# A change to a kernel

A Trainium2 kernel in Tile for eight cores. Each change is traced through the code before it is run; then its result is given, and at the end why.

## The inputs

From the reference program:

~~~python
kernel_name = 'mk_vit_tower_d1_tok_img768_r4_924ded'
~~~

The reference program's inputs, by name, type and shape, before any split over the cores:

~~~text
x: bfloat16 [8, 3, 128, 128]
L0_tok_gamma: bfloat16 [3840]
L0_tok_beta: bfloat16 [3840]
L0_tok_W: bfloat16 [3840, 192]
L0_tok_b: bfloat16 [192]
L0_attn_W_in: bfloat16 [902, 192]
L0_attn_conv_w: bfloat16 [512, 1, 4]
L0_attn_conv_b: bfloat16 [512]
L0_attn_dt_bias: bfloat16 [6]
L0_attn_A_log: bfloat16 [6]
L0_attn_D_param: bfloat16 [6]
L0_attn_norm_w: bfloat16 [384]
L0_attn_W_out: bfloat16 [192, 384]
L0_ffn_Ws: bfloat16 [192, 9]
L0_ffn_bs: bfloat16 [9]
L0_ffn_W1: bfloat16 [9, 192, 768]
L0_ffn_b1: bfloat16 [9, 768]
L0_ffn_W2: bfloat16 [9, 768, 192]
L0_ffn_b2: bfloat16 [9, 192]
~~~

## The kernel

This version passes the check below.

~~~python
from concourse import mybir, bass
import contextlib
F32 = mybir.dt.float32
BF = mybir.dt.bfloat16
U32 = mybir.dt.uint32
AF = mybir.ActivationFunctionType
OP = mybir.AluOpType
AX = mybir.AxisListType
ET = mybir.EngineType
def input_shard_spec():
    return {"x": (("core_a", "core_b", "hbm"), None, None, None)}
def bc(ap, axis, n):
    a = ap.unsqueeze(axis)
    shape = list(a.shape)
    shape[axis] = n
    return a.broadcast_to(shape)
def kernel(tc, ins, outs):
    nc = tc.nc
    ins = {k: v[tuple([slice(None)] * len(v.shape))] for k, v in ins.items()}
    x = ins["x"]
    out = outs[0][:, :, :]
    EPS = 1e-5
    es = contextlib.ExitStack()
    with es:
        cp = es.enter_context(tc.sbuf_pool(name="const", bufs=1))
        wk = es.enter_context(tc.sbuf_pool(name="work", bufs=1))
        ps = es.enter_context(tc.psum_pool(name="ps", bufs=1))
        es.enter_context(tc.manual_schedule(engines={ET.PE, ET.Activation, ET.SP, ET.DVE, ET.Pool}))
        mm, act, dve, pool, sp_q = nc.tensor.matmul, nc.scalar, nc.vector, nc.gpsimd, nc.sync
        def sb(shape, dt, name, p=wk):
            return p.tile(shape, dt, name=name)
        def zero(eng, ap2d):
            eng.memset(ap2d.bitcast(U32), 0)
        pa = ps.tile([128, 512], F32, name="pa")
        pb = ps.tile([128, 512], F32, name="pb")
        pc = ps.tile([128, 512], F32, name="pc")
        pd = ps.tile([128, 512], F32, name="pd")
        px_pool = contextlib.ExitStack()
        pxp = px_pool.enter_context(tc.psum_pool(name="pxp", bufs=1))
        pX = pxp.tile([128, 4, 2, 256], F32, name="pX")
        Xa = sb([128, 3, 3, 128], BF, "Xa")
        Xb = sb([128, 2, 3, 128], BF, "Xb")
        Wz = sb([128, 3, 192], BF, "Wz", cp)
        Wx = sb([128, 4, 192], BF, "Wx", cp)
        cwr = sb([128, 2048], BF, "cwr", cp)
        cwB = sb([128, 4, 512], BF, "cwB", cp)
        WxT0 = sb([128, 512], BF, "WxT0", cp)
        WxT1 = sb([64, 512], BF, "WxT1", cp)
        Wt = sb([128, 30, 192], BF, "Wt", cp)
        gb = sb([128, 2, 30], BF, "gb", cp)
        Wo = sb([128, 384], BF, "Wo", cp)
        Wo2 = sb([64, 384], BF, "Wo2", cp)
        w1a = sb([128, 9, 768], BF, "w1a", cp)
        w1b = sb([65, 9, 768], BF, "w1b", cp)
        w2 = sb([128, 9, 6, 192], BF, "w2", cp)
        Wdt = sb([6, 192], BF, "Wdt", cp)
        trow = sb([66, 192], BF, "trow", cp)
        WcT0 = sb([128, 4, 512], BF, "WcT0", cp)
        WcT1 = sb([65, 4, 512], BF, "WcT1", cp)
        WzT0 = sb([128, 384], BF, "WzT0", cp)
        WzT1 = sb([65, 384], BF, "WzT1", cp)
        WdtT0 = sb([128, 6], BF, "WdtT0", cp)
        WdtT1 = sb([65, 6], BF, "WdtT1", cp)
        Alog = sb([128, 6], BF, "Alog", cp)
        Dp = sb([128, 6], BF, "Dp", cp)
        nw = sb([128, 384], BF, "nw", cp)
        Ws0 = sb([128, 9], BF, "Ws0", cp)
        Ws1 = sb([65, 9], BF, "Ws1", cp)
        b2 = sb([9, 192], BF, "b2", cp)
        Win = ins["L0_attn_W_in"]
        W1, W2 = ins["L0_ffn_W1"], ins["L0_ffn_W2"]
        KC = [0, 6, 12, 18, 23, 27, 30]
        def tokrows(t, width, c0, cn):
            return bass.AP(t.tensor, t.offset + c0, [[30 * width, 8], [240 * width, 16], [1, cn]])
        xh = x[0].rearrange("c h w -> h c w")
        zz = sb([128, 512], BF, "zz", cp)
        ones = sb([128, 132], BF, "ones", cp)
        zero(dve, zz[:])
        dve.memset(ones[:], 1.0)
        dve.memset(Xa[:, 1, :, 0:1], 0.0)
        dve.memset(Xa[:, 2, :, 127:128], 0.0)
        sp_q.dma_start(out=Xa[:, 0], in_=xh)
        act.preload_act_table_set("natural_log_exp_and_others")
        act.dma_start(out=cwr[0:128:32, :], in_=ins["L0_attn_conv_w"].rearrange("c o k -> o (c k)").broadcast_to([4, 2048]))
        for i in range(6):
            if i == 0:
                sp_q.dma_start(out=Wx[:], in_=Win[384:896, :].rearrange("(p j) m -> p j m", j=4))
            sp_q.dma_start(out=Wt[:, KC[i]:KC[i + 1], :], in_=tokrows(ins["L0_tok_W"], 192, KC[i] * 192, (KC[i + 1] - KC[i]) * 192))
        sp_q.dma_start(out=Wz[:], in_=Win[0:384, :].rearrange("(p j) m -> p j m", j=3))
        sp_q.dma_start(out=Wo[:], in_=ins["L0_attn_W_out"][0:128, :])
        sp_q.dma_start(out=Wo2[:], in_=ins["L0_attn_W_out"][128:192, :])
        for e0 in range(0, 9, 3):
            sp_q.dma_start(out=w1a[:, e0:e0 + 3, :], in_=W1[e0:e0 + 3, 0:128, :].rearrange("e d f -> d e f"))
            sp_q.dma_start(out=w1b[0:64, e0:e0 + 3, :], in_=W1[e0:e0 + 3, 128:192, :].rearrange("e d f -> d e f"))
            if e0 == 0:
                sp_q.dma_start(out=Ws0[:], in_=ins["L0_ffn_Ws"][0:128, :])
                sp_q.dma_start(out=Ws1[0:64, :], in_=ins["L0_ffn_Ws"][128:192, :])
                sp_q.dma_start(out=Ws1[64:65, :], in_=ins["L0_ffn_bs"].unsqueeze(0))
                sp_q.dma_start(out=b2[:], in_=ins["L0_ffn_b2"])
                sp_q.dma_start(out=w1b[64:65, :, :], in_=ins["L0_ffn_b1"].unsqueeze(0))
        for e in range(9):
            sp_q.dma_start(out=w2[:, e].rearrange("p (a i) d -> p a (i d)", i=2), in_=W2[e].rearrange("(a p i) d -> p a (i d)", a=3, i=2))
        act.dma_start(out=gb[:, 0], in_=tokrows(ins["L0_tok_gamma"], 1, 0, 30))
        act.dma_start(out=gb[:, 1], in_=tokrows(ins["L0_tok_beta"], 1, 0, 30))
        dve.memset(trow[64:66, :], 0.0)
        Xq = sb([128, 3, 128], BF, "Xq")
        def asel(o, i, pattern, base, cm, cmp, fill=0.0):
            pool.affine_select(out=o, in_=i, pattern=pattern, base=base, channel_multiplier=cm, compare_op=cmp, fill=fill)
        def warm(n, N=512, o=None):
            for _ in range(n):
                mm((pc if o is None else o)[:, 0:N], lhsT=zz[:, 0:128], rhs=zz[:, 0:N], start=True, stop=True)
        warm(4)
        warm(1, 256)
        def taps(k, o):
            mm(o[:], lhsT=ones[32 * k:32 * k + 1, 0:128], rhs=cwr[32 * k:32 * k + 1, k:2048:4], start=True, stop=True, tile_position=(32 * k, 0))
        identP = sb([128, 132], BF, "identP", cp)
        ident = identP[:, 2:130]
        xG = sb([128, 30, 64], BF, "xG")
        onef = sb([128, 8], F32, "onef", cp)
        mk = sb([128, 2, 8], F32, "mk", cp)
        mkb = sb([128, 2, 8], BF, "mkb", cp)
        mt = sb([128, 2, 8], F32, "mt", cp)
        own = mk[:, 1]
        pool.memset(onef[:], 1.0)
        asel(identP[:], ones[:], [[-1, 132]], 2, 1, OP.is_equal)
        for d, o in enumerate([pc, pd]):
            mm(o[:, 0:384], lhsT=identP[:, 1 + 2 * d:129 + 2 * d], rhs=Xa[:, 0].rearrange("p c w -> p (c w)"), start=True, stop=True)
        act.copy(Xb[:, 0].rearrange("p c w -> p (c w)"), pc[:, 0:384])
        asel(own, onef[:], [[-16, 8]], 0, 1, OP.is_ge)
        asel(own, own, [[16, 8]], 15, -1, OP.is_ge)
        asel(mt[:, 0], onef[:], [[-16, 8]], 1, 1, OP.is_ge)
        asel(mt[:, 0], mt[:, 0], [[16, 8]], 14, -1, OP.is_ge)
        asel(mt[:, 1], onef[:], [[-16, 8]], -1, 1, OP.is_ge)
        asel(mt[:, 1], mt[:, 1], [[16, 8]], 16, -1, OP.is_ge)
        pool.memset(xG[:].bitcast(U32)[:, :, 1:32], 0)
        pool.dma_start(out=Wdt[:], in_=Win[896:902, :])
        pool.dma_start(out=trow[65:66, :], in_=ins["L0_tok_b"].unsqueeze(0))
        pool.dma_start(out=WdtT1[64:65, :], in_=ins["L0_attn_dt_bias"].unsqueeze(0))
        pool.dma_start(out=WcT1[64:65, :, :], in_=bc(ins["L0_attn_conv_b"].unsqueeze(0), 1, 4))
        pool.dma_start(out=Alog[:], in_=ins["L0_attn_A_log"].partition_broadcast(128))
        pool.dma_start(out=nw[:], in_=ins["L0_attn_norm_w"].partition_broadcast(128))
        pool.dma_start(out=Dp[:], in_=ins["L0_attn_D_param"].partition_broadcast(128))
        uT0 = sb([128, 67], BF, "uT0")
        uT1 = sb([65, 67], BF, "uT1")
        vT0 = sb([128, 64], BF, "vT0")
        vT1 = sb([65, 64], BF, "vT1")
        pool.memset(uT0[:, 0:3], 0.0)
        pool.memset(uT1[0:64, 0:3], 0.0)
        pool.memset(uT1[64:65, :], 0.25)
        zero(pool, WzT1[64:65, :])
        pool.memset(vT1[64:65, :], 1.0)
        J = sb([128, 32], BF, "J", cp)
        T = sb([128, 2, 240], BF, "T", cp)
        zero(dve, T[:].rearrange("p a m -> p (a m)"))
        onec = sb([128, 1], F32, "onec", cp)
        epst = sb([64, 1], F32, "epst", cp)
        st = sb([64, 2], BF, "st")
        xT = sb([128, 30, 64], BF, "xT")
        dve.memset(onec[:], 1.0)
        dve.memset(epst[:], EPS)
        dve.tensor_tensor(J[:], ident[:, 0:32], ident[:, 32:64], OP.add)
        dve.tensor_tensor(J[:], J[:], ident[:, 64:96], OP.add)
        dve.tensor_tensor(T[:, :, 112:128], J[:].rearrange("p (a h) -> p a h", a=2), ident[:, 96:128].rearrange("p (a h) -> p a h", a=2), OP.add)
        dve.tensor_copy(Xa[:, 1, :, 1:128], Xa[:, 0, :, 0:127])
        dve.tensor_copy(Xa[:, 2, :, 0:127], Xa[:, 0, :, 1:128])
        dve.tensor_tensor(Xq[:], Xa[:, 0], Xa[:, 0], OP.mult)
        dve.tensor_tensor(mkb[:, 1], mt[:, 0], mt[:, 1], OP.add)
        dve.tensor_copy(mkb[:, 0], own)
        dve.tensor_tensor(mk[:, 0], own, mkb[:, 1], OP.add)
        dve.tensor_copy(Xb[:, 1].rearrange("p c w -> p (c w)"), pd[:, 0:384])
        def patch(X, c0, n, a):
            ps0 = X[:].ap[0][0]
            for i in range(2):
                for c in range(4):
                    for g in range(4):
                        bb = X[32 * g:32 * g + 32, 0, 0, 0:1]
                        mov = bass.AP(bb.tensor, bb.offset + 4 * c + 2 * i, [[ps0, 32], [128, n], [1, 2], [16, 8]])
                        mm(pX[32 * c:32 * c + 32, g, a, c0 * 16:(c0 + n) * 16], lhsT=T[32 * g:32 * g + 32, a, 112 - 16 * i:144 - 16 * i], rhs=mov, start=(i == 0), stop=(i == 1), tile_position=(32 * g, 32 * c))
        pS = pX[:, 0, :, 240:256].rearrange("p d (f t) -> p d f t", f=2)
        Lk = sb([128, 2, 2, 8, 8], F32, "Lk")
        patch(Xa, 0, 9, 0)
        patch(Xa, 0, 9, 1)
        act.copy(xG[:, :, 0:2], gb[:].rearrange("p t k -> p k t"))
        pxt0 = pa[:, 0:256].bitcast(BF)
        pxt1 = pc[0:64, 0:256].bitcast(BF)
        for j in range(4):
            nc.tensor.transpose(pxt0[:, j * 128:(j + 1) * 128], Wx[:, j, 0:128], ident)
        act.copy(WxT0[:].rearrange("m (p j) -> m j p", j=4), pxt0.rearrange("m (j p) -> m j p", j=4))
        patch(Xb, 9, 6, 0)
        patch(Xb, 9, 6, 1)
        for d, src in enumerate([Xa[:, 0], Xq[:]]):
            for c in range(3):
                mm(pS[:, d].rearrange("p f t -> p (f t)"), lhsT=src[:, c, :], rhs=mkb[:].rearrange("p f t -> p (f t)"), start=(c == 0), stop=(c == 2))
        for j in range(4):
            nc.tensor.transpose(pxt1[:, j * 128:(j + 1) * 128], Wx[:, j, 128:192], ident)
        act.copy(WxT1[:].rearrange("m (p j) -> m j p", j=4), pxt1.rearrange("m (j p) -> m j p", j=4))
        taps(1, pd)
        act.copy(cwB[:, 1], pd[:])
        e2 = sb([64, 1], F32, "e2")
        nmu = sb([64, 1], F32, "nmu")
        nvar = sb([64, 1], F32, "nvar")
        lnv = sb([64, 1], F32, "lnv")
        rstd0 = sb([64, 1], F32, "rstd0")
        ev0 = sb([64, 1], F32, "ev0")
        pXv = pX[:].rearrange("p g a c -> p (g a) c")[:, :, 0:240].rearrange("p r (k b w) -> p b k r w", b=2, w=8)
        P = pa[0:64, 256:448]
        def evac(k0, k1):
            if k0 < 15 < k1:
                evac(k0, 15)
                evac(15, k1)
                return
            b = k0 // 15
            o = xT[:, k0:k1, 0:64].rearrange("p k (r w) -> p k r w", w=8)
            dve.tensor_tensor(o, pXv[:, b, k0 - b * 15:k1 - b * 15], bc(bc(gb[:, 0, k0:k1], 2, 8), 3, 8), OP.mult)
        def gm(k):
            mm(pb[64:128, 0:192], lhsT=xG[:, k, :], rhs=Wt[:, k, :], start=(k == 0), stop=(k == 29))
        def pmm(c):
            for k in range(KC[c], KC[c + 1]):
                if k + 3 < 30:
                    gm(k + 3)
                mm(P, lhsT=xT[:, k, 0:64], rhs=Wt[:, k, :], start=(k == 0), stop=False)
        pst = pd[:, 128:160].bitcast(BF)
        stT = sb([66, 64], BF, "stT")
        gbw = sb([66, 192], BF, "gbw")
        for k in range(3):
            gm(k)
        evac(0, 3)
        evac(3, KC[1])
        evac(KC[1], KC[2])
        for d in range(2):
            dve.tensor_tensor(Lk[:, d], bc(pS[:, d], 3, 8), bc(mk[:], 2, 8), OP.mult)
        evac(KC[2], KC[3])
        pool.tensor_tensor(WcT1[0:64, 1], WxT1[:], cwB[0:64, 1], OP.mult)
        pmm(0)
        pmm(1)
        for d in range(2):
            for f in range(2):
                mm(pd[0:64, d:d + 1], lhsT=Lk[:, d, f].rearrange("p a b -> p (a b)"), rhs=onec[:], start=(f == 0), stop=(f == 1))
        pmm(2)
        U = sb([128, 64], BF, "U", cp)
        Ls = sb([128, 64], BF, "Ls", cp)
        expA = sb([128, 3], F32, "expA")
        UA = sb([128, 3, 64], F32, "UA", cp)
        DI = sb([128, 3, 64], BF, "DI", cp)
        for r in range(2):
            hf = slice(r * 64, r * 64 + 64)
            asel(U[hf], ones[hf, 0:64], [[1, 64]], 0, -1, OP.is_ge)
            asel(Ls[hf], ones[hf, 0:64], [[-1, 64]], 0, 1, OP.is_gt)
        evac(KC[3], KC[4])
        evac(KC[4], KC[5])
        evac(KC[5], KC[6])
        px_pool.close()
        ps2 = es.enter_context(tc.psum_pool(name="ps2", bufs=1))
        put = ps2.tile([128, 512], F32, name="put")
        junk = ps2.tile([128, 512], F32, name="junk")
        pe_ = ps2.tile([128, 512], F32, name="pe_")
        pf_ = ps2.tile([128, 512], F32, name="pf_")
        pmm(3)
        taps(0, junk)
        taps(2, pe_)
        taps(3, pf_)
        dve.tensor_scalar(nmu[:], pd[0:64, 0:1], -1.0 / 3840, None, OP.mult)
        dve.tensor_scalar(e2[:], pd[0:64, 1:2], 1.0 / 3840, EPS, OP.mult, OP.add)
        dve.tensor_scalar(st[:, 0:1], pd[0:64, 0:1], -1.0 / 3840, None, OP.mult)
        dve.scalar_tensor_tensor(nvar[:], nmu[:], nmu[:], e2[:], OP.mult, OP.subtract)
        act.activation(lnv[:], nvar[:], AF.Ln, scale=-1.0)
        act.activation(st[:, 1:2], lnv[:], AF.Exp, scale=0.5)
        act.activation(rstd0[:], lnv[:], AF.Exp, scale=-0.5)
        dve.tensor_tensor(WcT0[:, 1], WxT0[:], cwB[:, 1], OP.mult)
        dve.tensor_copy(cwB[:, 0], junk[:])
        act.copy(cwB[:, 2], pe_[:])
        act.copy(cwB[:, 3], pf_[:])
        pool.tensor_tensor(WcT1[0:64, 0], WxT1[:], cwB[0:64, 0], OP.mult)
        pool.tensor_tensor(WcT1[0:64, 2], WxT1[:], cwB[0:64, 2], OP.mult)
        dve.tensor_scalar(ev0[:], nvar[:], -EPS, None, OP.mult)
        for r in range(2):
            hf = slice(r * 64, r * 64 + 64)
            act.activation(expA[hf], Alog[hf, r:6:2], AF.Exp)
        pool.tensor_scalar(WdtT1[64:65, :], WdtT1[64:65, :], 4.0, None, OP.mult)
        pool.tensor_scalar(expA[:], expA[:], -1.0, None, OP.mult)
        pool.tensor_tensor(UA[:], bc(expA[:], 2, 64), bc(U[:], 1, 3), OP.mult)
        pool.tensor_tensor(Wo[:], Wo[:], nw[:], OP.mult)
        pmm(4)
        nc.tensor.transpose(pst[64:66, :], st[:], ident[0:64, 0:64], tile_position=(0, 64))
        dve.tensor_copy(stT[64:66, :], pst[64:66, :])
        pmm(5)
        dve.tensor_tensor(gbw[64:66, :], pb[64:66, 0:192], trow[64:66, :], OP.add)
        dve.tensor_tensor(WcT0[:, 0], WxT0[:], cwB[:, 0], OP.mult)
        pzt0 = pd[:, 0:192].bitcast(BF)
        pzt1 = pc[0:64, 256:448].bitcast(BF)
        for j in range(3):
            nc.tensor.transpose(pzt1[:, j * 128:(j + 1) * 128], Wz[:, j, 128:192], ident[:])
        mm(P, lhsT=stT[64:66, :], rhs=gbw[64:66, :], start=False, stop=True)
        halves = [slice(0, 64), slice(64, 128)]
        bn = sb([64, 6], F32, "bn")
        mv = sb([64, 2], F32, "mv")
        l1 = sb([64, 1], F32, "l1")
        r1 = sb([64, 1], F32, "r1")
        u = sb([64, 192], BF, "u")
        dr1 = sb([64, 64], BF, "dr1")
        h0 = sb([64, 192], F32, "h0")
        dve.bn_stats(bn[:], P)
        dve.bn_aggr(mv[:], bn[:])
        for j in range(3):
            nc.tensor.transpose(pzt0[:, j * 128:(j + 1) * 128], Wz[:, j, 0:128], ident[:])
        pwd = pd[:, 256:288].bitcast(BF)
        nc.tensor.transpose(pwd[:, 0:6], Wdt[:, 0:128], ident[0:6, 0:6])
        nc.tensor.transpose(pwd[0:64, 8:14], Wdt[:, 128:192], ident[0:6, 0:6])
        warm(3, 512, pe_)
        act.copy(WzT1[0:64, :].rearrange("m (p j) -> m j p", j=3), pzt1.rearrange("m (j p) -> m j p", j=3))
        act.activation(l1[:], mv[:, 1:2], AF.Ln, bias=ev0[:])
        act.activation(r1[:], l1[:], AF.Exp, scale=-0.5)
        act.activation(h0[:], P, AF.Copy, scale=rstd0[:])
        dve.tensor_scalar(u[:], P, mv[:, 0:1], None, OP.subtract)
        dve.tensor_copy(WdtT0[:], pwd[:, 0:6])
        dve.tensor_copy(WdtT1[0:64, :], pwd[0:64, 8:14])
        dve.tensor_scalar(dr1[:], ident[0:64, 0:64], r1[:], None, OP.mult)
        mm(put[:, 0:64], lhsT=u[:, 0:128], rhs=dr1[:], start=True, stop=True)
        mm(junk[0:64, 64:128], lhsT=u[:, 128:192], rhs=dr1[:], start=True, stop=True)
        warm(1, 512, pe_)
        act.copy(uT0[:, 3:67], put[:, 0:64])
        act.copy(uT1[0:64, 3:67], junk[0:64, 64:128])
        dve.tensor_tensor(WcT0[:, 2], WxT0[:], cwB[:, 2], OP.mult)
        dve.tensor_tensor(WcT0[:, 3], WxT0[:], cwB[:, 3], OP.mult)
        dve.tensor_tensor(WcT1[0:64, 3], WxT1[:], cwB[0:64, 3], OP.mult)
        act.copy(WzT0[:].rearrange("m (p j) -> m j p", j=3), pzt0.rearrange("m (j p) -> m j p", j=3))
        U0 = uT0[:, 3:67]
        U1 = uT1[:, 3:67]
        pdt = put[:, 64:67]
        pBC = pf_[:, 0:64]
        px = pc[:, 0:192]
        pz = pb[:, 256:448]
        pseg = junk[:, 128:320]
        pG = pf_[:, 128:192]
        def pairs(o, terms, first=True, last=True):
            for i, (l, w) in enumerate(terms):
                for r in range(2):
                    mm(o[halves[r]], lhsT=l, rhs=w(r), start=(first and i == 0), stop=(last and i == len(terms) - 1))
        pairs(pdt, [(U0, lambda r: WdtT0[:, r:6:2]), (U1, lambda r: WdtT1[:, r:6:2])])
        def xw(k, wc):
            return lambda r: wc[:, k, 0:384].rearrange("p (h two c) -> p two h c", two=2, c=64)[:, r]
        for k in range(4):
            mm(pBC, lhsT=WcT0[:, k, 384:512], rhs=uT0[:, k:k + 64], start=(k == 0), stop=False)
        for k in range(4):
            mm(pBC, lhsT=WcT1[:, k, 384:512], rhs=uT1[:, k:k + 64], start=False, stop=(k == 3))
        for j in range(3):
            mm(pb[:, 256 + j * 64:320 + j * 64], lhsT=WzT0[:, j * 128:(j + 1) * 128], rhs=U0, start=True, stop=False)
            mm(pb[:, 256 + j * 64:320 + j * 64], lhsT=WzT1[:, j * 128:(j + 1) * 128], rhs=U1, start=False, stop=True)
        pairs(px, [(uT0[:, k:k + 64], xw(k, WcT0)) for k in range(4)], last=False)
        pairs(px, [(uT1[:, k:k + 64], xw(k, WcT1)) for k in range(4)], first=False)
        dta = sb([128, 3], F32, "dta")
        dte = sb([128, 3], F32, "dte")
        dtl = sb([128, 3], F32, "dtl")
        dt = sb([128, 3], F32, "dt")
        rA = sb([128, 3, 64], BF, "rA")
        Udt = sb([128, 3, 64], F32, "Udt")
        def sig(src, n, name):
            e = sb([128, n], F32, name)
            dve.tensor_scalar(e[:], src, -1.0, 60.0, OP.mult, OP.min)
            return e
        def ex(e):
            act.activation(e[:], e[:], AF.Exp)
        def ln1(e):
            act.activation(e[:], e[:], AF.Ln, bias=1.0)
        def exn(e):
            act.activation(e[:], e[:], AF.Exp, scale=-1.0)
        E = sb([128, 3, 64], BF, "E")
        WoT = sb([128, 3, 192], BF, "WoT", cp)
        BC = sb([64, 2, 64], BF, "BC")
        xs = sb([128, 3, 64], BF, "xs")
        Gu = sb([128, 3, 64], BF, "Gu")
        M = sb([128, 3, 64], BF, "M")
        sz = sb([128, 192], BF, "sz")
        act.activation(dta[:], pdt, AF.Abs)
        act.activation(dte[:], dta[:], AF.Exp, scale=-1.0)
        act.activation(dtl[:], dte[:], AF.Ln, bias=1.0)
        sBC = sig(pBC, 64, "sBC")
        szg = sig(pz, 192, "szg")
        dve.scalar_tensor_tensor(dt[:], pdt, 0.0, dtl[:], OP.max, OP.add)
        ex(sBC)
        dve.tensor_tensor(rA[:], bc(dt[:], 2, 64), UA[:], OP.mult)
        pool.tensor_tensor(Udt[:], bc(dt[:], 2, 64), bc(U[:], 1, 3), OP.mult)
        pool.tensor_tensor(Wo2[:], Wo2[:], nw[0:64, :], OP.mult)
        for r in range(2):
            hf = slice(r * 64, r * 64 + 64)
            asel(DI[hf], bc(Dp[hf, r:6:2], 2, 64), [[0, 3], [-1, 64]], 0, 1, OP.is_equal)
        m0 = sb([64, 1], F32, "m0")
        v0e = sb([64, 1], F32, "v0e")
        r0q = sb([64, 1], F32, "r0q")
        pool.tensor_tensor(m0[:], mv[:, 0:1], rstd0[:], OP.mult)
        pool.tensor_tensor(r0q[:], rstd0[:], rstd0[:], OP.mult)
        pool.tensor_tensor(v0e[:], mv[:, 1:2], r0q[:], OP.mult)
        pool.tensor_scalar(v0e[:], v0e[:], EPS, None, OP.add)
        h0c = sb([64, 192], F32, "h0c")
        pool.tensor_scalar(h0c[:], h0[:], m0[:], None, OP.subtract)
        hTs = [sb([128, 448], BF, f"hT{i}") for i in range(9)]
        for t in hTs:
            pool.memset(t[:, 384:448], 0.0)
        I2 = sb([128, 64], BF, "I2", cp)
        for r in range(2):
            pool.tensor_copy(I2[r * 64:r * 64 + 64, :], ident[r * 64:r * 64 + 64, r * 64:r * 64 + 64])
        iota9 = sb([128, 9], F32, "iota9", cp)
        pool.iota(iota9[:], [[1, 9]], base=0, channel_multiplier=0, allow_small_or_imprecise_dtypes=True)
        warm(1, 512, pe_)
        for r in range(2):
            mm(pseg[halves[r]], lhsT=Ls[halves[r]], rhs=rA[halves[r]].rearrange("p h l -> p (h l)"), start=True, stop=True)
        warm(1, 256, pe_)
        ln1(sBC)
        sx = sig(px, 192, "sx")
        ex(szg)
        exn(sBC)
        ln1(szg)
        ex(sx)
        act.activation(E[:].rearrange("p h l -> p (h l)"), pseg, AF.Exp)
        ln1(sx)
        dve.tensor_tensor(BC[:, 0], sBC[0:64, :], pBC[0:64], OP.mult)
        dve.tensor_tensor(BC[:, 1], sBC[64:128, :], pBC[64:128], OP.mult)
        for r in range(2):
            mm(pG[halves[r]], lhsT=BC[:, 0], rhs=BC[:, 1], start=True, stop=True)
        pot = pd[:].bitcast(BF)
        for j in range(3):
            nc.tensor.transpose(pot[:, j * 192:j * 192 + 128], Wo[:, j * 128:(j + 1) * 128], ident[:])
        for j in range(3):
            nc.tensor.transpose(pot[:, j * 192 + 128:j * 192 + 192], Wo2[:, j * 128:(j + 1) * 128], ident[0:64, 0:64])
        warm(2, 512, pe_)
        exn(sx)
        exn(szg)
        act.copy(WoT[:], pot[:, 0:576].rearrange("p (j d) -> p j d", j=3))
        dve.tensor_tensor(Gu[:], bc(pG, 1, 3), Udt[:], OP.mult)
        dve.tensor_tensor(M[:], E[:], Gu[:], OP.mult)
        dve.tensor_tensor(xs[:].rearrange("p h c -> p (h c)"), sx[:], px, OP.mult)
        dve.tensor_tensor(sz[:], szg[:], pz, OP.mult)
        py = pf_[:, 256:448]
        for j in range(3):
            for i, w in enumerate([DI, M]):
                for r in range(2):
                    mm(pf_[halves[r], 256 + j * 64:320 + j * 64], lhsT=xs[halves[r], j, :], rhs=w[halves[r], j, :], start=(i == 0), stop=(i == 1))
        warm(1, 512, pe_)
        gT = sb([128, 3, 64], BF, "gT")
        sq = sb([128, 3, 64], BF, "sq")
        vq = sb([64, 1], F32, "vq")
        rq = sb([64, 1], F32, "rq")
        h1 = sb([64, 192], F32, "h1")
        pO = pe_[0:64, 0:192]
        pq = pa[0:64, 0:1]
        dve.tensor_tensor(gT[:].rearrange("p j t -> p (j t)"), py, sz[:], OP.mult)
        dve.tensor_tensor(sq[:], gT[:], gT[:], OP.mult)
        for j in range(3):
            mm(pO, lhsT=gT[:, j, :], rhs=WoT[:, j, :], start=(j == 0), stop=(j == 2))
        for j in range(3):
            mm(pq, lhsT=sq[:, j, :], rhs=ones[:, 0:1], start=(j == 0), stop=(j == 2))
        bnO = sb([64, 6], F32, "bnO")
        mvO = sb([64, 2], F32, "mvO")
        hO = sb([64, 192], F32, "hO")
        cO = sb([64, 1], F32, "cO")
        c2 = sb([64, 1], F32, "c2")
        ve2 = sb([64, 1], F32, "ve2")
        r2 = sb([64, 1], F32, "r2")
        v = sb([64, 192], BF, "v")
        dr2 = sb([64, 64], BF, "dr2")
        Oc = sb([64, 192], F32, "Oc")
        act.activation(vq[:], pq, AF.Ln, scale=1.0 / 384, bias=epst[:])
        act.activation(rq[:], vq[:], AF.Exp, scale=-0.5)
        dve.bn_stats(bnO[:], pO)
        dve.scalar_tensor_tensor(hO[:], pO, 2.0 / 192, h0c[:], OP.mult, OP.mult, accum_out=cO[:])
        dve.bn_aggr(mvO[:], bnO[:])
        dve.scalar_tensor_tensor(c2[:], mvO[:, 1:2], rq[:], cO[:], OP.mult, OP.add)
        dve.tensor_scalar(Oc[:], pO, mvO[:, 0:1], None, OP.subtract)
        act.activation(ve2[:], c2[:], AF.Ln, scale=rq[:], bias=v0e[:])
        act.activation(r2[:], ve2[:], AF.Exp, scale=-0.5)
        act.preload_act_table_set("gelu_and_others")
        dve.scalar_tensor_tensor(v[:], Oc[:], rq[:], h0c[:], OP.mult, OP.add)
        dve.tensor_scalar(dr2[:], ident[0:64, 0:64], r2[:], None, OP.mult)
        warm(6, 512, pd)
        mm(put[:, 0:64], lhsT=v[:, 0:128], rhs=dr2[:], start=True, stop=True)
        mm(junk[0:64, 0:64], lhsT=v[:, 128:192], rhs=dr2[:], start=True, stop=True)
        dve.tensor_copy(vT0[:], put[:, 0:64])
        dve.tensor_copy(vT1[0:64, :], junk[0:64, 0:64])
        dve.scalar_tensor_tensor(h1[:], pO, rq[:], h0[:], OP.mult, OP.add)
        phs = [pc, pd, pe_, pf_, put, pc, pd, pe_, pf_]
        pos = [pa, pb, junk, pa, pb, pa, put, pc]
        def hid(j):
            return slice((j // 2) * 256 + j % 2, (j // 2) * 256 + 256, 2)
        def w1mm(e):
            ph = phs[e]
            for j in range(6):
                mm(ph[:, j * 64:(j + 1) * 64], lhsT=w1a[:, e, hid(j)], rhs=vT0[:], start=True, stop=False)
                mm(ph[:, j * 64:(j + 1) * 64], lhsT=w1b[:, e, hid(j)], rhs=vT1[:], start=False, stop=True)
        def gelu(e):
            act.activation(hTs[e][:, 0:384], phs[e][:, 0:384], AF.Gelu)
        lg = sb([128, 9], F32, "lg")
        m8 = sb([128, 8], F32, "m8")
        hm = sb([128, 1], F32, "hm")
        ix = sb([128, 8], U32, "ix")
        th = sb([128, 9], F32, "th")
        ixf = sb([128, 1], F32, "ixf")
        den = sb([128, 9], F32, "den")
        rden = sb([128, 9], F32, "rden")
        exs = sb([128, 9], F32, "exs")
        sm = sb([128, 1], F32, "sm")
        pe = sb([128, 1], F32, "pe")
        we = sb([128, 9], F32, "we")
        ope = sb([128, 1], F32, "ope")
        web = sb([64, 9], BF, "web")
        wT = sb([9, 64], BF, "wT")
        osb = sb([64, 192], BF, "osb")
        pl = pa[:, 0:9]
        pwT = junk[0:9, 448:480].bitcast(BF)
        pb2 = junk[0:64, 0:192]
        for r in range(2):
            mm(pl[halves[r]], lhsT=vT0[:], rhs=Ws0[:], start=True, stop=False)
            mm(pl[halves[r]], lhsT=vT1[:], rhs=Ws1[:], start=False, stop=True)
        w1mm(0)
        w1mm(1)
        dve.tensor_copy(lg[:], pl)
        dve.max(m8[:], lg[:])
        dve.tensor_scalar(hm[:], m8[:, 0:1], -0.5, None, OP.mult)
        dve.max_index(ix[:], m8[:], lg[:])
        gelu(0)
        act.activation(th[:], lg[:], AF.Tanh, scale=0.5, bias=hm[:])
        gelu(1)
        for e in range(2, 5):
            w1mm(e)
            gelu(e)
        oh = sb([128, 9], F32, "oh")
        dve.tensor_copy(ixf[:], ix[:, 0:1])
        dve.tensor_scalar(oh[:], iota9[:], ixf[:], None, OP.is_equal)
        dve.tensor_scalar(oh[:, 0:1], oh[:, 0:1], -1.0, None, OP.add)
        dve.tensor_scalar(den[:], th[:], -1.0, 1.0, OP.mult, OP.add)
        dve.reciprocal(rden[:], den[:])
        dve.scalar_tensor_tensor(exs[:], th[:], 1.0, rden[:], OP.add, OP.mult, accum_out=sm[:])
        dve.reciprocal(pe[:], sm[:])
        dve.tensor_scalar(we[:, 0:1], oh[:, 0:1], pe[:], 1.0, OP.mult, OP.add)
        dve.tensor_scalar(we[:, 1:9], oh[:, 1:9], pe[:], None, OP.mult)
        acc2 = [sb([128, 192], F32, f"acc{i}") for i in range(2)]
        accb = [sb([128, 192], BF, f"accb{i}") for i in range(2)]
        tb = [sb([128, 192], BF, f"tb{i}") for i in range(2)]
        th8 = [sb([128, 96], BF, f"th8{i}") for i in range(2)]
        def w2mm(e):
            po = None if e == 8 else pos[e][:, 256:448]
            if e == 8:
                for i in range(2):
                    ph = [pd, pe_][i][:, 256:352]
                    for jj in range(3):
                        for r in range(2):
                            j = 2 * jj + r
                            mm(ph[halves[r]], lhsT=hTs[8][:, j * 64:j * 64 + 64], rhs=w2[:, 8, j, i * 96:i * 96 + 96], start=(jj == 0), stop=(jj == 2))
                    if i == 0:
                        act.activation(th8[0][:], ph, AF.Copy, scale=we[:, 8:9])
                    else:
                        dve.tensor_scalar(th8[1][:], ph, we[:, 8:9], None, OP.mult)
                return
            for jj in range(3):
                for r in range(2):
                    j = 2 * jj + r
                    mm(po[halves[r]], lhsT=hTs[e][:, j * 64:j * 64 + 64], rhs=w2[:, e, j, :], start=(jj == 0), stop=(jj == 2))
            i = e % 2
            if e == 6:
                act.activation(tb[0][:], po, AF.Copy, scale=we[:, e:e + 1])
            elif e == 7:
                dve.tensor_scalar(tb[1][:], po, we[:, e:e + 1], None, OP.mult)
            elif e < 2:
                dve.tensor_scalar(acc2[i][:], po, we[:, e:e + 1], None, OP.mult)
            else:
                dve.scalar_tensor_tensor((accb if e >= 4 else acc2)[i][:], po, we[:, e:e + 1], acc2[i][:], OP.mult, OP.add)
        dve.tensor_copy(web[:], we[0:64, :])
        for w2s, w1s in [((0, 1, 2, 3), (5, 6, 7, 8)), ((4, 5, 6, 7, 8), ())]:
            for f in w2s:
                w2mm(f)
            if w2s[0] == 0:
                nc.tensor.transpose(pwT, web[:], ident[0:64, 0:64])
                dve.tensor_copy(wT[:], pwT)
            for f in w1s:
                w1mm(f)
                gelu(f)
            if w2s[0] == 0:
                mm(pb2, lhsT=wT[:], rhs=b2[:], start=True, stop=False)
        for t in [accb[0], accb[1], tb[0], tb[1]]:
            mm(pb2, lhsT=I2[:], rhs=t[:], start=False, stop=False)
        for i in range(2):
            mm(pb2[:, i * 96:i * 96 + 96], lhsT=I2[:], rhs=th8[i][:], start=False, stop=(i == 1))
        dve.tensor_tensor(osb[:], pb2, h1[:], OP.add)
        every = sb([32, 8, 384], BF, "every")
        with tc.collective(replica_groups=[list(range(8))], shared_outs=[every[:]], sems=1) as cc:
            (recv,) = cc.sems
            inc = cc.remote_dma_broadcast_einops(every[:], osb[:], remote_sem=recv, repeat="R (p i) f -> S p R (i f)", sizes={"i": 2})
            cc.wait_inc(recv, inc, acquire=[every[:]])
        sp_q.dma_start(out=out.rearrange("b (p i) d -> p b (i d)", i=2), in_=every[:])
~~~

## The check

Each version is built for the chip and then run in the instruction-level simulator with its race detector on. The run must end, and the outputs must be finite and agree with the reference within bounds. A version can fail by a data race, a semaphore race, a deadlock, NaN or inf, wrong values, a read of memory that it has not written, or a refusal by the build. The simulator fills memory that was never written with NaN and refuses most reads of bytes that still belong to an earlier tile. Tile gives a tile its slot at its first write; tiles of one tag take their slots in the order in which the code first writes them, while other ready work may be reordered; a deadlock over slots is found when the kernel is built.

## Change 1, to the kernel above

~~~diff
--- before.py
+++ after.py
@@ -51,7 +51,8 @@
         Wo = sb([128, 384], BF, "Wo", cp)
         Wo2 = sb([64, 384], BF, "Wo2", cp)
         w1a = sb([128, 9, 768], BF, "w1a", cp)
-        w1b = sb([65, 9, 768], BF, "w1b", cp)
+        w1b = sb([128, 5, 768], BF, "w1b", cp)
+        B1 = sb([128, 400], BF, "B1", cp)
         w2 = sb([128, 9, 6, 192], BF, "w2", cp)
         Wdt = sb([6, 192], BF, "Wdt", cp)
         trow = sb([66, 192], BF, "trow", cp)
@@ -65,7 +66,7 @@
         Dp = sb([128, 6], BF, "Dp", cp)
         nw = sb([128, 384], BF, "nw", cp)
         Ws0 = sb([128, 9], BF, "Ws0", cp)
-        Ws1 = sb([65, 9], BF, "Ws1", cp)
+        Ws1 = sb([64, 9], BF, "Ws1", cp)
         b2 = sb([9, 192], BF, "b2", cp)
         Win = ins["L0_attn_W_in"]
         W1, W2 = ins["L0_ffn_W1"], ins["L0_ffn_W2"]
@@ -76,6 +77,7 @@
         zz = sb([128, 512], BF, "zz", cp)
         ones = sb([128, 132], BF, "ones", cp)
         zero(dve, zz[:])
+        zero(dve, B1[:])
         dve.memset(ones[:], 1.0)
         dve.memset(Xa[:, 1, :, 0:1], 0.0)
         dve.memset(Xa[:, 2, :, 127:128], 0.0)
@@ -91,15 +93,22 @@
         sp_q.dma_start(out=Wo2[:], in_=ins["L0_attn_W_out"][128:192, :])
         for e0 in range(0, 9, 3):
             sp_q.dma_start(out=w1a[:, e0:e0 + 3, :], in_=W1[e0:e0 + 3, 0:128, :].rearrange("e d f -> d e f"))
-            sp_q.dma_start(out=w1b[0:64, e0:e0 + 3, :], in_=W1[e0:e0 + 3, 128:192, :].rearrange("e d f -> d e f"))
+            if e0 == 3:
+                for h in range(2):
+                    sp_q.dma_start(out=w1b[64 * h:64 * h + 64, 2, 384 * h:384 * h + 384], in_=W1[4, 128:192, 384 * h:384 * h + 384])
+            else:
+                for h in range(2):
+                    f0 = (0 if e0 == 0 else 5) + h
+                    sp_q.dma_start(out=w1b[64 * h:64 * h + 64, e0 // 2:e0 // 2 + 2, :], in_=W1[f0:f0 + 3:2, 128:192, :].rearrange("e d f -> d e f"))
             if e0 == 0:
                 sp_q.dma_start(out=Ws0[:], in_=ins["L0_ffn_Ws"][0:128, :])
                 sp_q.dma_start(out=Ws1[0:64, :], in_=ins["L0_ffn_Ws"][128:192, :])
-                sp_q.dma_start(out=Ws1[64:65, :], in_=ins["L0_ffn_bs"].unsqueeze(0))
+                for h in range(2):
+                    sp_q.dma_start(out=B1[64 * h:64 * h + 18, 0:384], in_=ins["L0_ffn_b1"].rearrange("e (h f) -> (e h) f", h=2))
+                sp_q.dma_start(out=B1[0:1, 384:393], in_=ins["L0_ffn_bs"].unsqueeze(0))
                 sp_q.dma_start(out=b2[:], in_=ins["L0_ffn_b2"])
-                sp_q.dma_start(out=w1b[64:65, :, :], in_=ins["L0_ffn_b1"].unsqueeze(0))
         for e in range(9):
-            sp_q.dma_start(out=w2[:, e].rearrange("p (a i) d -> p a (i d)", i=2), in_=W2[e].rearrange("(a p i) d -> p a (i d)", a=3, i=2))
+            sp_q.dma_start(out=w2[:, e].rearrange("p (a i) d -> p a (i d)", i=3), in_=W2[e].rearrange("(a p i) d -> p a (i d)", a=2, i=3))
         act.dma_start(out=gb[:, 0], in_=tokrows(ins["L0_tok_gamma"], 1, 0, 30))
         act.dma_start(out=gb[:, 1], in_=tokrows(ins["L0_tok_beta"], 1, 0, 30))
         dve.memset(trow[64:66, :], 0.0)
@@ -143,12 +152,11 @@
         uT0 = sb([128, 67], BF, "uT0")
         uT1 = sb([65, 67], BF, "uT1")
         vT0 = sb([128, 64], BF, "vT0")
-        vT1 = sb([65, 64], BF, "vT1")
+        vT1 = sb([128, 64], BF, "vT1")
         pool.memset(uT0[:, 0:3], 0.0)
         pool.memset(uT1[0:64, 0:3], 0.0)
         pool.memset(uT1[64:65, :], 0.25)
         zero(pool, WzT1[64:65, :])
-        pool.memset(vT1[64:65, :], 1.0)
         J = sb([128, 32], BF, "J", cp)
         T = sb([128, 2, 240], BF, "T", cp)
         zero(dve, T[:].rearrange("p a m -> p (a m)"))
@@ -310,8 +318,8 @@
         act.copy(WzT1[0:64, :].rearrange("m (p j) -> m j p", j=3), pzt1.rearrange("m (j p) -> m j p", j=3))
         act.activation(l1[:], mv[:, 1:2], AF.Ln, bias=ev0[:])
         act.activation(r1[:], l1[:], AF.Exp, scale=-0.5)
+        dve.tensor_scalar(u[:], P, mv[:, 0:1], None, OP.subtract)
         act.activation(h0[:], P, AF.Copy, scale=rstd0[:])
-        dve.tensor_scalar(u[:], P, mv[:, 0:1], None, OP.subtract)
         dve.tensor_copy(WdtT0[:], pwd[:, 0:6])
         dve.tensor_copy(WdtT1[0:64, :], pwd[0:64, 8:14])
         dve.tensor_scalar(dr1[:], ident[0:64, 0:64], r1[:], None, OP.mult)
@@ -442,13 +450,27 @@
         rq = sb([64, 1], F32, "rq")
         h1 = sb([64, 192], F32, "h1")
         pO = pe_[0:64, 0:192]
-        pq = pa[0:64, 0:1]
+        pq = pb[0:64, 0:1]
         dve.tensor_tensor(gT[:].rearrange("p j t -> p (j t)"), py, sz[:], OP.mult)
         dve.tensor_tensor(sq[:], gT[:], gT[:], OP.mult)
         for j in range(3):
             mm(pO, lhsT=gT[:, j, :], rhs=WoT[:, j, :], start=(j == 0), stop=(j == 2))
         for j in range(3):
             mm(pq, lhsT=sq[:, j, :], rhs=ones[:, 0:1], start=(j == 0), stop=(j == 2))
+        phs = [pc, pd, pf_, pb, (put, junk), pc, pd, pf_, pb]
+        pl = pa[:, 0:9]
+        def b1mm(e, g):
+            hg = halves[g]
+            for i in range(3):
+                o = phs[e][:, 0:384].rearrange("p (h i t) -> p i h t", h=2, i=3)[:, i]
+                mm(o, lhsT=B1[hg, i:384:3], rhs=bc(ident[hg, 64 * g + 2 * e:64 * g + 2 * e + 2], 2, 64), start=(i == 0), stop=False)
+        for e in [0, 1, 2]:
+            b1mm(e, e % 2)
+        for i in range(3):
+            for h in range(2):
+                mm(phs[4][h][:, h * 192 + i * 64:h * 192 + i * 64 + 64], lhsT=B1[halves[h], i:384:3], rhs=bc(ident[halves[h], 64 * h + 8 + h], 1, 64), start=(i == 0), stop=False)
+        warm(5, 512, pa)
+        mm(pl, lhsT=ones[0:64, 0:128], rhs=B1[0:64, 384:393], start=True, stop=False)
         bnO = sb([64, 6], F32, "bnO")
         mvO = sb([64, 2], F32, "mvO")
         hO = sb([64, 192], F32, "hO")
@@ -460,6 +482,7 @@
         dr2 = sb([64, 64], BF, "dr2")
         Oc = sb([64, 192], F32, "Oc")
         act.activation(vq[:], pq, AF.Ln, scale=1.0 / 384, bias=epst[:])
+        b1mm(3, 1)
         act.activation(rq[:], vq[:], AF.Exp, scale=-0.5)
         dve.bn_stats(bnO[:], pO)
         dve.scalar_tensor_tensor(hO[:], pO, 2.0 / 192, h0c[:], OP.mult, OP.mult, accum_out=cO[:])
@@ -471,22 +494,32 @@
         act.preload_act_table_set("gelu_and_others")
         dve.scalar_tensor_tensor(v[:], Oc[:], rq[:], h0c[:], OP.mult, OP.add)
         dve.tensor_scalar(dr2[:], ident[0:64, 0:64], r2[:], None, OP.mult)
-        warm(6, 512, pd)
-        mm(put[:, 0:64], lhsT=v[:, 0:128], rhs=dr2[:], start=True, stop=True)
-        mm(junk[0:64, 0:64], lhsT=v[:, 128:192], rhs=dr2[:], start=True, stop=True)
-        dve.tensor_copy(vT0[:], put[:, 0:64])
-        dve.tensor_copy(vT1[0:64, :], junk[0:64, 0:64])
-        dve.scalar_tensor_tensor(h1[:], pO, rq[:], h0[:], OP.mult, OP.add)
-        phs = [pc, pd, pe_, pf_, put, pc, pd, pe_, pf_]
-        pos = [pa, pb, junk, pa, pb, pa, put, pc]
+        mm(pe_[:, 256:320], lhsT=v[:, 0:128], rhs=dr2[:], start=True, stop=True)
+        for r in range(2):
+            mm(pe_[halves[r], 320:384], lhsT=v[:, 128:192], rhs=dr2[:], start=True, stop=True)
+        dve.tensor_copy(vT0[:], pe_[:, 256:320])
+        dve.tensor_copy(vT1[:], pe_[:, 320:384])
+        pos = [pa, pe_, put, junk, pa, pe_, pc, pd]
         def hid(j):
-            return slice((j // 2) * 256 + j % 2, (j // 2) * 256 + 256, 2)
-        def w1mm(e):
-            ph = phs[e]
-            for j in range(6):
-                mm(ph[:, j * 64:(j + 1) * 64], lhsT=w1a[:, e, hid(j)], rhs=vT0[:], start=True, stop=False)
-                mm(ph[:, j * 64:(j + 1) * 64], lhsT=w1b[:, e, hid(j)], rhs=vT1[:], start=False, stop=True)
+            return slice((j // 3) * 384 + j % 3, (j // 3) * 384 + 384, 3)
+        def w1mm(slot, below, above):
+            lo, hi = halves
+            for (l, r) in zip(below, above):
+                for (e, j, o), h in [(l, lo), (r, hi)]:
+                    mm(o[:, j * 64:(j + 1) * 64], lhsT=w1a[h, e, hid(j)], rhs=vT0[h], start=False, stop=False)
+            for (l, r) in zip(below, above):
+                for (e, j, o), h in [(l, hi), (r, lo)]:
+                    mm(o[:, j * 64:(j + 1) * 64], lhsT=w1a[h, e, hid(j)], rhs=vT0[h], start=False, stop=False)
+            for (l, r) in zip(below, above):
+                for (e, j, o), h in [(l, lo), (r, hi)]:
+                    mm(o[:, j * 64:(j + 1) * 64], lhsT=w1b[h, slot, hid(j)], rhs=vT1[h], start=False, stop=((l, r) == (below[-1], above[-1])))
+        def w1pair(slot, e):
+            w1mm(slot, [(e, j, phs[e]) for j in range(6)], [(e + 1, j, phs[e + 1]) for j in range(6)])
         def gelu(e):
+            if e == 4:
+                for h in range(2):
+                    act.activation(hTs[e][:, h * 192:h * 192 + 192], phs[e][h][:, h * 192:h * 192 + 192], AF.Gelu)
+                return
             act.activation(hTs[e][:, 0:384], phs[e][:, 0:384], AF.Gelu)
         lg = sb([128, 9], F32, "lg")
         m8 = sb([128, 8], F32, "m8")
@@ -504,34 +537,36 @@
         web = sb([64, 9], BF, "web")
         wT = sb([9, 64], BF, "wT")
         osb = sb([64, 192], BF, "osb")
-        pl = pa[:, 0:9]
-        pwT = junk[0:9, 448:480].bitcast(BF)
-        pb2 = junk[0:64, 0:192]
-        for r in range(2):
-            mm(pl[halves[r]], lhsT=vT0[:], rhs=Ws0[:], start=True, stop=False)
-            mm(pl[halves[r]], lhsT=vT1[:], rhs=Ws1[:], start=False, stop=True)
-        w1mm(0)
-        w1mm(1)
+        pwT = pa[0:9, 0:32].bitcast(BF)
+        pb2 = pf_[0:64, 0:192]
+        for r in range(2):
+            mm(pl[halves[r]], lhsT=vT0[:], rhs=Ws0[:], start=False, stop=False)
+        for r in range(2):
+            mm(pl[halves[r]], lhsT=vT1[0:64], rhs=Ws1[:], start=False, stop=True)
+        w1pair(0, 0)
         dve.tensor_copy(lg[:], pl)
         dve.max(m8[:], lg[:])
         dve.tensor_scalar(hm[:], m8[:, 0:1], -0.5, None, OP.mult)
         dve.max_index(ix[:], m8[:], lg[:])
+        dve.scalar_tensor_tensor(h1[:], pO, rq[:], h0[:], OP.mult, OP.add)
+        act.activation(th[:], lg[:], AF.Tanh, scale=0.5, bias=hm[:])
         gelu(0)
-        act.activation(th[:], lg[:], AF.Tanh, scale=0.5, bias=hm[:])
         gelu(1)
-        for e in range(2, 5):
-            w1mm(e)
-            gelu(e)
+        w1pair(1, 2)
+        gelu(2)
+        gelu(3)
         oh = sb([128, 9], F32, "oh")
+        dve.tensor_scalar(den[:], th[:], -1.0, 1.0, OP.mult, OP.add)
         dve.tensor_copy(ixf[:], ix[:, 0:1])
         dve.tensor_scalar(oh[:], iota9[:], ixf[:], None, OP.is_equal)
+        dve.reciprocal(rden[:], den[:])
         dve.tensor_scalar(oh[:, 0:1], oh[:, 0:1], -1.0, None, OP.add)
-        dve.tensor_scalar(den[:], th[:], -1.0, 1.0, OP.mult, OP.add)
-        dve.reciprocal(rden[:], den[:])
         dve.scalar_tensor_tensor(exs[:], th[:], 1.0, rden[:], OP.add, OP.mult, accum_out=sm[:])
         dve.reciprocal(pe[:], sm[:])
         dve.tensor_scalar(we[:, 0:1], oh[:, 0:1], pe[:], 1.0, OP.mult, OP.add)
         dve.tensor_scalar(we[:, 1:9], oh[:, 1:9], pe[:], None, OP.mult)
+        w1mm(2, [(4, j, put) for j in range(3)], [(4, j, junk) for j in range(3, 6)])
+        gelu(4)
         acc2 = [sb([128, 192], F32, f"acc{i}") for i in range(2)]
         accb = [sb([128, 192], BF, f"accb{i}") for i in range(2)]
         tb = [sb([128, 192], BF, f"tb{i}") for i in range(2)]
@@ -540,7 +575,7 @@
             po = None if e == 8 else pos[e][:, 256:448]
             if e == 8:
                 for i in range(2):
-                    ph = [pd, pe_][i][:, 256:352]
+                    ph = [put, junk][i][:, 256:352]
                     for jj in range(3):
                         for r in range(2):
                             j = 2 * jj + r
@@ -564,17 +599,23 @@
             else:
                 dve.scalar_tensor_tensor((accb if e >= 4 else acc2)[i][:], po, we[:, e:e + 1], acc2[i][:], OP.mult, OP.add)
         dve.tensor_copy(web[:], we[0:64, :])
-        for w2s, w1s in [((0, 1, 2, 3), (5, 6, 7, 8)), ((4, 5, 6, 7, 8), ())]:
-            for f in w2s:
-                w2mm(f)
-            if w2s[0] == 0:
-                nc.tensor.transpose(pwT, web[:], ident[0:64, 0:64])
-                dve.tensor_copy(wT[:], pwT)
-            for f in w1s:
-                w1mm(f)
-                gelu(f)
-            if w2s[0] == 0:
-                mm(pb2, lhsT=wT[:], rhs=b2[:], start=True, stop=False)
+        w2mm(0)
+        w2mm(1)
+        for slot, e in [(3, 5), (4, 7)]:
+            b1mm(e, 0)
+            b1mm(e + 1, 1)
+            w1pair(slot, e)
+            gelu(e)
+            gelu(e + 1)
+        w2mm(2)
+        w2mm(3)
+        nc.tensor.transpose(pwT, web[:], ident[0:64, 0:64])
+        dve.tensor_copy(wT[:], pwT)
+        w2mm(4)
+        w2mm(5)
+        mm(pb2, lhsT=wT[:], rhs=b2[:], start=True, stop=False)
+        for f in range(6, 9):
+            w2mm(f)
         for t in [accb[0], accb[1], tb[0], tb[1]]:
             mm(pb2, lhsT=I2[:], rhs=t[:], start=False, stop=False)
         for i in range(2):
~~~

### Trace

1. Hunks in order.
 - `w1b` becomes [128, 5, 768], `B1` [128, 400] is added, `Ws1` shrinks to 64 rows.
 - `B1` is zeroed on DVE.
 - The loads of `w1b`, `B1`, `Ws1` and `w2` change; `w2` moves to a=2, i=3.
 - `vT1` grows to 128 partitions and loses its row of ones.
 - `u` is issued before `h0`.
 - `pq` moves from `pa` to `pb`; `phs` and `pl` are defined early; `b1mm` puts biases into `pc`, `pd`, `pf_`, later `pb`, and a separate loop puts those of e=4 into `put`, `junk`; `warm` goes to `pa`.
 - The transposes of `v` go to `pe_` columns 256:384; `pos`, `hid`, `w1mm`, `gelu` are rewritten.
 - `pwT` moves to `pa`, `pb2` to `pf_`; `h1` moves later; the router lines are reordered.
 - The w1/w2 tail is unrolled with new banks.

2. Do the `w1b` slots match their reads? For e0=0, `e0 // 2` is 0, so slots 0:2. With h=0, `W1[0:3:2]` gives experts 0, 2 in partitions 0:64; with h=1, `W1[1:4:2]` gives 1, 3 above. For e0=3, slot 2 holds expert 4, columns 0:384 below and 384:768 above. For e0=6, `e0 // 2` is 3: experts 5, 7 below and 6, 8 above in slots 3 and 4. The calls are `w1pair(0, 0)`, `w1pair(1, 2)`, `w1mm(2, ...)` for expert 4 and `[(3, 5), (4, 7)]`. All five agree. The unwritten parts of slot 2 are below 384:768 and above 0:384; expert 4 reads j 0..2 below (`hid` 0..383) and j 3..5 above (384..767), so no unwritten byte is read.

3. Hidden order. `hid(j)` gives 384·(j//3) + 3p + j%3, 128 elements (j=5: 386, 389, ..., 767). `w2` holds row a·384 + 3p + i at index 3a+i. The same j indexes both. `gelu` keeps column j·64, and for e=4 takes `put` 0:192 and `junk` 192:384, where `w1mm(2, ...)` writes j 0..2 and j 3..5. The layout agrees.

4. Biases. `B1` row 64g + 2e + h receives b1[e, 384h:384h+384] through "(e h) f", 18 rows per half. `b1mm` takes `ident[hg, 64 * g + 2 * e:64 * g + 2 * e + 2]`: its two columns select rows 2e and 2e+1 of that half. The last e=8 gives rows 16, 17, within 18. Output columns h·192 + i·64 equal j·64 with j = 3h+i, and weights `i:384:3` give hidden 384h + 3p + i. For e=4, column 64h+8+h selects row 8+h, right. The other rows are read too, as K is 64; `zero(dve, B1[:])` fills all 400 columns (200 words), before the DMAs in program order, so 0·0 and not NaN. `bs` sits in row 0, columns 384:393, and `ones[0:64]` sums it with zero rows.

5. Is accumulation onto the bias sound? The Trainium skill's PSUM page says a first matmul clears the written bits of the whole bank in the quadrants it writes. In `b1mm`, i=0 clears and writes columns 0:64 and 192:256; i=1, 2 find clear bits and overwrite. All 384 columns then carry set bits, and `w1mm` adds with start=False. Between fill and use, does another start=True hit the bank? For `pc`, `pd`, `pf_`, `put`, `junk`: after the fills come `warm(5, 512, pa)`, the `pl` bias in `pa`, `b1mm(3, 1)` in `pb`, and three transposes in `pe_`. None touches them. `pl` follows the warm in `pa`, and the next start there is `w2mm(0)`, after `lg` has copied it. In the second round, `w2mm(0)` and `w2mm(1)` use `pa` and `pe_`, and fills of `pc`, `pd` are used at once; then `pf_`, `pb`. Each fill survives.

6. Live data under the reused banks. `pb`: `pz` is read by `sz` before `pq`; `vq` reads `pq` before `b1mm(3, 1)`. `pe_`: pO (0:192) must survive the new writes at 256:384; a start clears bits, not data, so `h1` still reads pO, and `w2mm(1)` comes after `h1` and writes 256:448 only. `pf_`: `py` is read by `gT`, ahead of the fill. `put`: `pdt` long read. `pb2` starts in `pf_` after `gelu(7)` in program order. `w2mm(6)` in `pc` and `w2mm(7)` in `pd` follow gelu 5 and 6. `w2mm(8)` takes `put` and `junk` 256:352 after the DVE reads of w2mm(2) and (3). `pwT` in `pa` 0:32 is copied before `w2mm(4)`. Cross-engine pairs on a bank are dependencies that the framework records within each tile. Every dependency points back in program order, so the fixed engine orders form no cycle.

7. Could two row tiles write one bank at once? Such a pair raises a collision, the PSUM page warns, and the framework gives two TensorE instructions only queue order. In `w1mm` pass one alternates lower rows into bank A and upper rows into bank B. At the turn, the sequence is lower→A (index 10), upper→B (11), upper→A (12), lower→B (13). Index 12 needs the upper rows that 11 holds, and 10 started before 11 with the same N=64. The TensorE page has matmuls start and end in program order, so 10 has ended streaming when 12 starts. Index 13 and bank B: 11 used the upper rows, and 12 on those rows waited for it, with 13 starting after 12. The next turn is the mirror image.

8. Fills keep the pattern: `b1mm` uses `e % 2`, then 1 for e=3, and 0 and 1 for pairs (5,6), (7,8), so the first pass meets its own row tile; the e=4 fill puts lower rows in `put` and upper in `junk`, as pass one does. `pl` mixes K=128 with lower rows, and K=128 needs every row group. No printed line overlaps two row tiles in one bank. How strictly the detector judges queue order alone is not stated; that remains the risk.

9. Operands. `w1a[h]` with `vT0[h]`, `w1b[h]` with `vT1[h]`, `B1[hg]` with `ident[hg]`: each pair starts on the same partition, 0 or 64. `vT1` is filled in both halves by the two `pe_[halves[r], 320:384]` matmuls and one copy; `vT1[0:64]` meets the 64-row `Ws1`. Nothing reads the vanished ones row. The stop test compares tuples whose j differ before any AP is compared. On hardware, unstopped columns matter little, as the last flag has no effect there.

10. Remaining edits. `u` and `h0` read P in the other order, neither writing it. `th` follows `lg` and `hm` and needs Tanh, as before. `den`, `rden`, `oh` keep their dependences. Experts run 0..8, so `acc2`, `accb`, `tb` are written before use. SBUF shrinks: `w1b` drops from 13824 to 7680 bytes per partition, `B1` adds 800.

11. Weighing: no faulty line was found. The riskiest access is the swap of row tiles inside one bank in `w1mm`; it is closed by the interleaving `[(l, hi), (r, lo)]` with matmuls ending in order. The forecast is a pass, with a bank conflict as the leading alternative.

Verdict before the run: it passes the check (chance of passing: 77 in 100).

### Result

The version failed with a data race.

~~~text
concourse.bass_interp.WorkerRaceCondition: Worker process crashed during simulation: 1 (exit code 1), 2 (exit code 1), 3 (exit code 1), 4 (exit code 1), 5 (exit code 1), 6 (exit code 1), 7 (exit code 1), 8 (exit code 1)
Worker 1 raised bass_rust.PsumBankConflict: PSUM bank conflict (core 0): PE WRITE(pc_107) and the earlier PE WRITE(pc_107) both use PSUM bank 2, partitions 0-31, and nothing orders them: the earlier instruction is PE instruction #680 and engine PE is only synchronized with PE instructions through #650. PSUM collision: two Tensor Engine matmuls from different row tiles (stationary operands at SBUF partitions 0 and 64, tiling mode 64x128) write the same PSUM bank quadrant (partitions 0-127 and 0-127) without ordering. The PE array runs different row tiles of one tiling mode concurrently; on trn2 [cut]
Prior Instruction I-793 :  PE Matmult out=[dt.float32@pc_107_set+320:[[512, 128], [1, 64]]] in=[dt.bfloat16@vT0_223_set:[[64, 64], [1, 64]], dt.bfloat16@w1a_125_set+386:[[6912, 64], [3, 128]]] start_tensor_calc=False stop_tensor_calc=False tile_size=(64, 128) tile_position=(0, 0) ldweights=False  layer=timed_kernel
Current Instruction I-795 :  PE Matmult out=[dt.float32@pc_107_set:[[512, 128], [1, 64]]] in=[dt.bfloat16@vT0_223_set+4096:[[64, 64], [1, 64]], dt.bfloat16@w1a_125_set+442368:[[6912, 64], [3, 128]]] start_tensor_calc=False stop_tensor_calc=False tile_size=(64, 128) tile_position=(64, 0) ldweights=False  layer=timed_kernel
Prior Instruction Traceback:
File "kernel.py", line 546, in kernel
w1pair(0, 0)
File "kernel.py", line 517, in w1pair
w1mm(slot, [(e, j, phs[e]) for j in range(6)], [(e + 1, j, phs[e + 1]) for j in range(6)])
File "kernel.py", line 509, in w1mm
mm(o[:, j * 64:(j + 1) * 64], lhsT=w1a[h, e, hid(j)], rhs=vT0[h], start=False, stop=False)
~~~

## Trying a fix

The conflict lies between two matmuls into pc of w1pair(0, 0). I-793 is the last lower-row one of the first w1a loop (column 320, j=5, tile_position (0, 0)). I-795 is the first of the swapped loop (column 0, upper rows, (64, 0)). Both run in mode 64x128, and queue order does not order different row tiles. PE is synchronized only through #650, short of #680. The line `[(l, hi), (r, lo)]` set it off; every w1mm call repeats it. One repair is to give each bank in `w1mm` one row tile. A wait between the loops would also do, but w1a and vT0 fill 128 rows, so one K=128 matmul replaces both halves, and the biases and w1b already keep lower rows in the first bank and upper rows in the second. The message is cut after "on trn2".

~~~diff
--- before.py
+++ after.py
@@ -506,9 +506,6 @@
             lo, hi = halves
             for (l, r) in zip(below, above):
-                for (e, j, o), h in [(l, lo), (r, hi)]:
-                    mm(o[:, j * 64:(j + 1) * 64], lhsT=w1a[h, e, hid(j)], rhs=vT0[h], start=False, stop=False)
-            for (l, r) in zip(below, above):
-                for (e, j, o), h in [(l, hi), (r, lo)]:
-                    mm(o[:, j * 64:(j + 1) * 64], lhsT=w1a[h, e, hid(j)], rhs=vT0[h], start=False, stop=False)
+                for (e, j, o) in [l, r]:
+                    mm(o[:, j * 64:(j + 1) * 64], lhsT=w1a[:, e, hid(j)], rhs=vT0[:], start=False, stop=False)
             for (l, r) in zip(below, above):
                 for (e, j, o), h in [(l, lo), (r, hi)]:
~~~

Within mode 64x128 every bank now sees one row tile, in bias fill and w1b alike, and the sums are unchanged. The new risk is unsynchronized neighbours of different modes, such as `b1mm(6, 1)` followed by a K=128 matmul in pd. The message limits the collision to row tiles of one mode, and the passing kernel already follows K=128 matmuls into P with the two-row `stT` one. A hidden fault in the unrolled tail, not reached so far, is the other risk. Chance of passing: 86 in 100.

The patched version passed the check.

The run confirms that the check accepts one row tile per bank in mode 64x128, with K=128 matmuls next to them, as at `b1mm(6, 1)` in `pd`; the patched version was not run on a chip. One row tile per bank holds for the bias fills and the matmuls of `w1mm`, not for the whole kernel: the transposes of `Wo2` write `pd` from the lower rows before `b1mm(1, 1)` writes it from the upper rows, and there the copy into `WoT`, which reads `pd` on another engine, orders the two. The patch cures the fault and adds no wait. It gives up the pairing of row tiles for `w1a` and keeps it for `w1b`. All the calls share `w1mm`, and the printed code shows no other place to mend.

## Why change 1 failed

The rule that decides is the PSUM page's: different row tiles may not access one bank at the same time, and software has to order them. For two TensorE accesses to one bank of one tile, with no other engine's access to it between them, Tile adds nothing beyond queue order. Before the change `w1mm` used K=128 and K=65 operands starting at partition 0, so no bank in it changed row tile.

A chip is exposed too. The PSUM page measured error 1004, or silently wrong sums, for such writes. Whether this exact pair, with one matmul between, overlaps was not run.

The trace in hindsight. Step 7 found the pair (its index 10 and 12) and cited the warning, then closed it with "10 has ended streaming when 12 starts". That assumed that start and end in program order replace synchronization. The TensorE page does give in-order start and end, but it also has row tiles starting about 4 ns apart and one matmul's drain overlapping the next one's fill; the end of streaming is not the end of PSUM writes. The printed swap on the same `o` was enough to decide. The same claim for index 13 falls with it, and so does the next turn, which step 7 passed as "the mirror image".

Step 8's "No printed line overlaps two row tiles in one bank" and step 11's closing by interleaving are therefore unsupported. Step 8's reading of the fills holds: each meets its own row tile, and that let the patched version leave them alone.

To carry over. When a change splits a matmul's contraction into row tiles, list the stationary start partitions that write each PSUM bank and quadrant in one tiling mode; two different ones on the same quadrant with no synchronization between them are a fault, even where other matmuls of that mode stand between in the queue.
